# A change to a kernel

A Trainium2 kernel in raw Bass. Each change is traced through the code before it is run; then its result is given, and at the end why.

## The inputs

From the reference program:

~~~python
kernel_name = 'mk_gnn_preln_d1_gnn_r8_b86b4c'
_drawn_inputs = setup_inputs
def setup_inputs(seed: int=0):
    np.random.seed(seed)
    _w = jnp.asarray
    def _rec_inputs():
        import jax
        import jax.numpy as jnp
        _gk = jax.random.key(seed)
        x = -0.000202 + 1 * jax.random.normal(jax.random.fold_in(_gk, 1), (12500, 64), jnp.float32)
        src = jax.random.randint(jax.random.fold_in(_gk, 2), (400000,), 0, 12500, jnp.int32)
        dst = jax.random.randint(jax.random.fold_in(_gk, 3), (400000,), 0, 12500, jnp.int32)
        _o = jnp.argsort(dst, stable=True)
        src = src[_o]
        dst = dst[_o]
        return (x, src, dst)
    x, src, dst = _rec_inputs()
    def _L0_gnn_setup():
        import jax, jax.numpy as jnp
        import numpy as np
        N = 12500
        E = 150000
        D = 64
        L = 3
        key = jax.random.key(seed)
        ks = jax.random.split(key, 8)
        s = 1.0 / np.float32(np.sqrt(D))
        x = jax.random.normal(ks[0], (N, D), jnp.float32)
        edge_index = jax.random.randint(ks[1], (2, E), 0, N, dtype=jnp.int32)
        W1 = jax.random.normal(ks[2], (L, D, D), jnp.float32) * s
        b1 = jnp.zeros((L, D), jnp.float32)
        W2 = jax.random.normal(ks[3], (L, D, D), jnp.float32) * s
        b2 = jnp.zeros((L, D), jnp.float32)
        Wf = jax.random.normal(ks[4], (D, D), jnp.float32) * s
        bf = jnp.zeros((D,), jnp.float32)
        return {'x': x, 'edge_index': edge_index, 'W1': W1, 'b1': b1, 'W2': W2, 'b2': b2, 'Wf': Wf, 'bf': bf}
    _L0_gnn_all = _L0_gnn_setup()
    _L0_gnn_in = {k: v for k, v in _L0_gnn_all.items() if k in ('W1', 'b1', 'W2', 'b2', 'Wf', 'bf')}
    del _L0_gnn_all
    return {'x': x, 'src': src, 'dst': dst, 'L0_gnn_W1': _L0_gnn_in['W1'], 'L0_gnn_b1': _L0_gnn_in['b1'], 'L0_gnn_W2': _L0_gnn_in['W2'], 'L0_gnn_b2': _L0_gnn_in['b2'], 'L0_gnn_Wf': _L0_gnn_in['Wf'], 'L0_gnn_bf': _L0_gnn_in['bf']}
def setup_inputs(seed=0):
    import zlib
    import numpy as np
    out = dict(_drawn_inputs(seed))
    spreads = {'L0_gnn_b1': (0.0, 0.1), 'L0_gnn_b2': (0.0, 0.1), 'L0_gnn_bf': (0.0, 2.0)}
    factors = {'x': 119.276}
    for name, (base, spread) in spreads.items():
        noise = np.random.default_rng([zlib.crc32(name.encode()), seed]).standard_normal(out[name].shape)
        drawn = base * np.exp(spread * noise) if base else spread * noise
        out[name] = jnp.asarray(drawn.astype(out[name].dtype))
    for name, factor in factors.items():
        out[name] = (out[name] * factor).astype(out[name].dtype)
    return out
~~~

## The kernel

This version passes the check below. Parts that the changes do not touch are left out, as marked.

~~~python
from contextlib import ExitStack
import numpy as np
import concourse.bass as bass
from concourse import mybir
from concourse.alu_op_type import AluOpType as ALU
F32, F16, F8 = mybir.dt.float32, mybir.dt.float16, mybir.dt.float8e4
I32, U16, U8 = mybir.dt.int32, mybir.dt.uint16, mybir.dt.uint8
ACT = mybir.ActivationFunctionType
AX = mybir.AxisListType
ds = bass.ds
P = 128
N, D, L, E = 12500, 64, 3, 400000
KT = -(-N // P)
NP = KT * P
TAIL = N - (KT - 1) * P
GN = 4
HALF = NP // 2
HALF_T = KT // 2
HI = P // GN
LO = HALF // HI
TG = P // GN
MAIN, OVER = 128, 64
WIN = MAIN + OVER
GRAN = 16
ROWS = E // GRAN
FAN = 32
TOP = -(-ROWS // FAN)
LAST_START = ROWS - WIN // GRAN
WT = -(-KT * TG // P)
PAIRS = TG // 2
TRIO = 3
WAVE = 4
MAINS = 2 * WAVE
WKEYS = WAVE * TRIO
BATCH = 2
KINDS = 3
KEYS = KINDS * PAIRS * TRIO
NIBBLE = 16
COUNT_UNIT = 2.0 ** -9
LO_BITS = 9
PK = 100
PC = E // PK
ROUND = 12582912.0
BIG = 1 << 24
HOTS = 4
PSLOTS = 3
BUILD = KT // 2
TB = PAIRS // BATCH
IB = 2 * TB
TW = PAIRS // WAVE
IW = 2 * TW
WB = WAVE // BATCH
KEEP_LAG = 2
WITH = LO + 2
NB = 448
SBB = 4
SBC = NB * SBB
SBH = SBC // 2
SBT = SBC // P
SB = NP // SBC
CK = 7
CH = KT // CK
RING = 4
WIDE = 2
SLOT_LOADS = [len(range(s, CH, RING)) for s in range(RING)]
ORDER = [c for c in range(CH) if c % SB < SB - 1] + [SB - 1, CH - 1]
EARLY = CH - 2
EARLY_PEAKS = 2 * (SB - 1)
SCALED = 2.0 ** 10
SCALED_LIMIT = 2.0 ** 15
EPS = 1e-5
LN_SUM_TO_MEAN = 1.0 / D
def gnn_kernel(nc, x, src, dst, W1, b1, W2, b2, Wf, bf, out):
    ctx = ExitStack()
    with ctx:
        def sb(name, shape, dt):
            return ctx.enter_context(nc.sbuf_tensor(name, shape, dt))
        def sem(name):
            return ctx.enter_context(nc.semaphore(name))
        def scratch(name, shape, dt):
            return nc.dram_tensor(name, shape, dt, kind="Internal").ap()
# ... lines 82 to 90 left out
        hT = sb("hT", [P, NP], F32)
        msg = sb("msg", [P, KT, D], F32)
        parts = sb("parts", [P, KT, P], F16)
# ... lines 94 to 101 left out
        ident16 = sb("ident16", [P, P], F16)
        ones = sb("ones", [P, P], F32)
        ones16 = sb("ones16", [P, 2], F16)
        iota = sb("iota", [P, LO], F16)
        node_i = sb("node_i", [P, WT], I32)
        node = sb("node", [P, WT], F32)
        node_hi = sb("node_hi", [P, WT], F32)
        cnt = sb("cnt", [P, WT], F32)
        row = sb("row", [P, WT], F32)
        row_i = sb("row_i", [P, WT], I32)
# ... lines 112 to 119 left out
        ARENA = 95232
        arena = sb("arena", [P, ARENA], U8)
        def view(at, shape, dt, rows=P):
            size = {F32: 4, I32: 4, F16: 2, U8: 1}[dt]
            n = size * int(np.prod(shape))
            assert at % 4 == 0 and at + n <= ARENA
            v = arena[0:rows, at:at + n].bitcast(dt)
            if len(shape) == 2:
                v = v.rearrange("p (a b) -> p a b", a=shape[0])
            if len(shape) == 3:
                v = v.rearrange("p (a b c) -> p a b c", a=shape[0], b=shape[1])
            return v, at + n
        dst_t, at = view(0, [PC], I32, PK)
        src_t, at = view(at, [PC], I32, PK)
        pa, at = view(at, [PC], F32, PK)
        pb, at = view(at, [PC], F32, PK)
        pc, at = view(at, [PC], I32, PK)
        firsts, at = view(at, [ROWS // PK], I32, PK)
        first_i, at = view(at, [TOP], I32, 1)
        first_f, at = view(at, [TOP], F32, 1)
        keys, at = view(0, [4 * WT, KEYS], F16)
        win, end = view(at, [WT, WIN], I32)
        win_row, end = view(end, [WT, WIN], I32)
        win_rowf = win_row.bitcast(F32)
        fan, end = view(end, [WT, FAN], I32)
        fan_f, _ = view(at, [WT, FAN], F32)
        compare, _ = view(at, [TOP], F32)
        col_key, end = view(ARENA - 2 * KINDS * WT * 2 * P, [WT, 2 * P], F16)
        row_key, end = view(end, [WT, 2 * P], F16)
        weight, end = view(end, [WT, 2 * P], F16)
        assert end <= ARENA
        hot_c, at = view(at, [HOTS, WKEYS, WITH], F16)
        hot_r, at = view(at, [HOTS, WKEYS, P], F16)
        stage, at = view(at, [2 * TG, LO], U8)
        key_now = sb("key_now", [P, 2, KEYS, 2], F16)
# ... lines 155 to 157 left out
        row_edges, _ = view(ARENA - 2 * BUILD * IB * 2 * BATCH, [BUILD * IB, 2 * BATCH], F16)
        ring, at = view(0, [RING, CK * SBH], U8)
        spread, at = view(at, [WIDE, 2, CK * SBH], U8)
        zP, at = view(at, [SBC], F32)
        U, at = view(at, [SBC], F32, D)
        hN, at = view(at, [SBC], F32, D)
        V, at = view(at, [SBC], F32, D)
        x_t, at = view(at, [SBT, D], F32)
        out_t, at = view(at, [SBT, D], F32)
        tile_h, at = view(0, [D], F32)
        tile_agg, at = view(at, [D], F32)
        tile_x, at = view(at, [D], F32)
        tile_z, at = view(at, [D], F32)
        tile_hn, at = view(at, [D], F32)
        tile_m, at = view(at, [D], F32)
        zT_g, at = view(at, [P], F32, D)
        uT_g, at = view(at, [P], F32, D)
        hT_g, at = view(at, [P], F32, D)
        vT_g, at = view(at, [P], F32, D)
        e_dst, at = view(at, [1], I32)
        e_src, at = view(at, [1], I32)
        e_to, at = view(at, [1], I32)
        e_srcf, at = view(at, [1], F32)
        e_seen, at = view(at, [1], F32)
        e_msg, at = view(at, [D], F32)
        e_agg, at = view(at, [D], F32)
        e_diag, at = view(at, [P], F32)
        e_same, at = view(at, [P], F32)
        e_before, at = view(at, [P], F32)
        below, at = view(at, [P], F32)
        ps = ctx.enter_context(nc.psum_tensor("ps", [P, 8, 512], F32))
        s = {n: sem(n) for n in (
            "dst_loaded", "src_loaded", "x_loaded", "weights_loaded", "constants_made", "pad_made", "x_padded",
            "firsts_made", "firsts_stored", "tops_loaded", "tops_cast", "tops_spread",
            "packed_made", "packed_stored", "rows_found", "fans_gathered", "starts_found", "windows_gathered",
            "vector_chain", "variance_made", "root_made", "h0_made", "h0_stored", "h0_turned", "h0_kept", "h_zeroed",
            "keys_made", "keys_turned", "keys_kept", "keys_copied", "overs_copied", "rows_made", "hots_made", "overs_weighted", "inverses_made", "batch_multiplied", "batch_kept",
            "counts_stored_0", "counts_stored_1",
            "h_copied", "hidden0_done", "hidden0_kept", "message0_done", "message_kept",
            "peak_found", "peak_made", "peak_shared", "scale_made", "upper_made", "parts_made",
# ... lines 198 to 202 left out
            "tensor", "scalar", "vector", "loaded", "stored", "zeros_made", "agg_cleared", "below_made")}
        es = [{n: sem(f"edges_{n}_{l}") for n in (
            "dst_loaded", "src_loaded", "messages", "sums", "vector", "tensor", "added")} for l in range(L)]
        counts_loaded = [sem(f"counts_loaded_{r}") for r in range(RING)]
        counts_stored = [s["counts_stored_0"], s["counts_stored_1"]]
        chain = [0]
        def link(ins, eng):
            chain[0] += 1
            ins.then_inc(s["vector_chain"], 1)
            eng.wait_ge(s["vector_chain"], chain[0])
        passed = {e: sem(f"waits_passed_{e}") for e in ("sync", "scalar", "tensor", "gpsimd")}
        def wait_alone(eng, semaphore, value):
            eng.wait_ge(semaphore, value)
            if not isinstance(value, int):
                eng.sem_inc(passed[{"SP": "sync", "Activation": "scalar", "PE": "tensor", "Pool": "gpsimd"}[eng.engine.name]], 1)
        TILE_SIGNALS = {"tensor": [3] + [6] * (L - 1) + [4], "scalar": [2] + [4] * (L - 1) + [3],
                        "vector": [2] + [3] * (L - 1) + [3], "loaded": [16] + [32] * (L - 1) + [48],
                        "stored": [16] + [32] * (L - 1) + [16]}
        EDGE_CHUNKS = E // P
        def tiles_before(kind, l, t):
            each = TILE_SIGNALS[kind]
            return t * each[l + 1] + KT * sum(each[:l + 1])
        def general(eng, tile, edges):
            eng.wait_ge(s["verdict"], 1)
            fine = eng.value_load(good_i[0:1, 0:1], min_val=0, max_val=1)
            with eng.If(fine < 1):
                for l in range(-1, L):
                    if tile is not None:
                        with eng.Fori(0, KT - 1) as i:
                            tile(l, i)
                        tile(l, KT - 1)
                    if edges is not None and l < L - 1:
                        edges(l + 1)
        block = ctx.enter_context(nc.Block())
        @block.sync
        def _(sp):
            sp.dma_start(dst_t, dst.rearrange("(p c) -> p c", p=PK)).then_inc(s["dst_loaded"], 16)
            sp.dma_start(src_t, src.rearrange("(p c) -> p c", p=PK)).then_inc(s["src_loaded"], 16)
            weights = [(W1s[0:D], W1.rearrange("l k m -> k l m")), (W1s[D:P], W1.rearrange("l k m -> k l m")),
                       (W2s[:], W2.rearrange("l k m -> k l m")), (Wfs[:], Wf), (b1s[:], b1.rearrange("l d -> d l")),
# ... lines 243 to 259 left out
            sp.wait_ge(s["h0_made"], 1)
            sp.dma_start(h0_dram.rearrange("(k p) d -> p k d", p=P), msg[:]).then_inc(s["h0_stored"], 16)
            with sp.Fori(0, BUILD) as i:
                for u in range(2):
                    wait_alone(sp, s["batch_kept"], i * IB + (u + 1) * TB)
                    sp.dma_start(counts_dram[ds(i * 2 + u, 1)].rearrange("k g p n -> p (k g) n"),
                                 stage[:, u * TG:(u + 1) * TG, :]).then_inc(counts_stored[u], 16)
            sp.wait_ge(counts_stored[0], 16 * BUILD)
            sp.wait_ge(counts_stored[1], 16 * BUILD)
            def load_stretch(sbase, l, first):
                g = sbase + l * SB
                for c in range(CH):
                    r = c % RING
# ... lines 273 to 327 left out
            def edges(l):
                sp.wait_ge(gs["stored"], tiles_before("stored", l, 0))
                sp.wait_ge(gs["zeros_made"], 1)
                sp.dma_start(agg_dram.rearrange("(k p) d -> p k d", p=P), msg[:]).then_inc(gs["agg_cleared"], 16)
                sp.wait_ge(gs["agg_cleared"], 16 * (l + 1))
                with sp.Fori(0, EDGE_CHUNKS) as c:
                    sp.dma_start(e_dst, dst[ds(c * P, P)].unsqueeze(1)).then_inc(es[l]["dst_loaded"], 16)
                    sp.dma_start(e_src, src[ds(c * P, P)].unsqueeze(1)).then_inc(es[l]["src_loaded"], 16)
                    wait_alone(sp, es[l]["added"], c * 16 + 16)
            general(sp, tile, edges)
        @block.gpsimd
        def _(pool):
            nc.gpsimd.memset(msg[:, KT - 1, :], 0.0).then_inc(s["x_padded"], 1)
            pool.wait_ge(s["x_padded"], 1)
            pool.dma_start(msg[:, 0:KT - 1, :], x[0:(KT - 1) * P, :].rearrange("(k p) d -> p k d", p=P)).then_inc(
                s["x_loaded"], 16)
            pool.dma_start(msg[0:TAIL, KT - 1, :], x[(KT - 1) * P:N, :]).then_inc(s["x_loaded"], 16)
            nc.gpsimd.memset(pad_i[:], BIG).then_inc(s["pad_made"], 1)
            nc.gpsimd.memset(ones16[:], 1.0).then_inc(s["constants_made"], 1)
            nc.gpsimd.memset(ones[:], 1.0).then_inc(s["constants_made"], 1)
            nc.gpsimd.iota(iota[:], pattern=[[1, LO]], base=0, channel_multiplier=0,
                           allow_small_or_imprecise_dtypes=True).then_inc(s["constants_made"], 1)
            nc.gpsimd.iota(node_i[:], pattern=[[GN * P, WT]], base=0, channel_multiplier=GN).then_inc(
                s["constants_made"], 1)
            pool.wait_ge(s["constants_made"], 4)
            nc.gpsimd.affine_select(out=ident[:], in_=ones[:], compare_op=ALU.is_equal, fill=0.0, base=0,
                                    pattern=[[-1, P]], channel_multiplier=1).then_inc(s["constants_made"], 1)
            pool.wait_ge(s["constants_made"], 5)
            nc.gpsimd.tensor_copy(ident16[:], ident[:]).then_inc(s["constants_made"], 1)
            pool.wait_ge(s["constants_made"], 6)
            nc.gpsimd.memset(hT[D:P, :], 0.0).then_inc(s["h_zeroed"], 1)
            pool.wait_ge(s["h_zeroed"], 1)
            pool.wait_ge(s["rows_found"], 1)
            pool.wait_ge(s["firsts_stored"], 32)
            for t in range(WT):
                pool.indirect_dma_start(fan[:, t, :], None, firsts_dram.rearrange("(r f) -> r f", f=FAN),
                                        bass.IndirectOffsetOnAxis(ap=row_i[:, t:t + 1], axis=0)).then_inc(
                    s["fans_gathered"], 16)
            pool.wait_ge(s["starts_found"], 1)
            pool.wait_ge(s["packed_stored"], 16)
            for t in range(WT):
                pool.indirect_dma_start(win[:, t, :], None, packed_dram.rearrange("(r f) -> r f", f=GRAN),
                                        bass.IndirectOffsetOnAxis(ap=start_i[:, t:t + 1], axis=0)).then_inc(
                    s["windows_gathered"], 16)
            pool.wait_ge(s["h0_kept"], -(-KT // 4))
            pool.wait_ge(s["keys_kept"], WT)
            def copy_keys(i, u, first):
                if not first:
                    pool.wait_ge(s["hots_made"], ((i - 1) * 2 + u + 1) * TW)
                tile_keys = keys[:, ds(i * 2 + u, 1), :].rearrange("p a k -> p (a k)")
                nc.gpsimd.tensor_copy(key_now[:, u, :, :], tile_keys.unsqueeze(2).to_broadcast([P, KEYS, 2])).then_inc(
                    s["keys_copied"], 1)
                if not first:
                    pool.wait_ge(s["overs_weighted"], ((i - 1) * 2 + u + 1) * TB)
                weights = tile_keys[:, 2 * PAIRS * TRIO:].rearrange("p (b c) -> p b c", c=WKEYS)[:, :, MAINS:WKEYS]
                nc.gpsimd.tensor_copy(over_weight[:, u, :, :], weights).then_inc(s["overs_copied"], 1)
            def prepare(i, first):
                if not first:
                    pool.wait_ge(s["hidden0_done"], i)
                nc.gpsimd.tensor_copy(hS[:], hT[0:D, ds(i * 2 * P, 2 * P)]).then_inc(s["h_copied"], 1)
                for q in range(IW):
                    u, slot = q // TW, q % HOTS
                    if q % TW == 0:
                        wait_alone(pool, s["keys_copied"], i * 2 + u + 1)
                    if not first or q >= HOTS:
                        wait_alone(pool, s["batch_multiplied"], i * IB + (q - HOTS + 1) * WB)
# ... lines 394 to 422 left out
            def edges(l):
                if l == 0:
                    nc.gpsimd.affine_select(out=below, in_=ones[:], compare_op=ALU.is_gt, fill=0.0, base=0,
                                            pattern=[[-1, P]], channel_multiplier=1).then_inc(gs["below_made"], 1)
                with pool.Fori(0, EDGE_CHUNKS) as c:
                    wait_alone(pool, es[l]["dst_loaded"], c * 16 + 16)
                    pool.indirect_dma_start(e_msg, None, m_dram, bass.IndirectOffsetOnAxis(ap=e_dst, axis=0)).then_inc(
                        es[l]["messages"], 16)
                    wait_alone(pool, es[l]["src_loaded"], c * 16 + 16)
                    pool.indirect_dma_start(e_agg, None, agg_dram, bass.IndirectOffsetOnAxis(ap=e_src, axis=0)).then_inc(
                        es[l]["sums"], 16)
                    wait_alone(pool, es[l]["vector"], c * 7 + 7)
                    pool.indirect_dma_start(agg_dram, bass.IndirectOffsetOnAxis(ap=e_to, axis=0), e_agg, None,
                                            bounds_check=NP - 1, oob_is_err=False).then_inc(es[l]["added"], 16)
            general(pool, None, edges)
        @block.vector
        def _(dve):
            v = nc.vector
            dve.wait_ge(s["dst_loaded"], 16)
            v.tensor_copy(firsts, dst_t.rearrange("p (c g) -> p c g", g=GRAN)[:, :, 0]).then_inc(s["firsts_made"], 1)
            dve.wait_ge(s["src_loaded"], 16)
            link(v.tensor_scalar(pa, src_t, 1.0 / LO, -0.5 + 1.0 / 1024, ALU.mult, ALU.add), dve)
            link(v.tensor_scalar(pb, pa, ROUND, ROUND, ALU.add, ALU.subtract), dve)
            link(v.scalar_tensor_tensor(pc, pb, -float(LO), src_t, ALU.mult, ALU.add), dve)
            link(v.tensor_scalar(pa, src_t, float(HALF), HI - 0.5, ALU.is_ge, ALU.mult), dve)
            link(v.tensor_tensor(pb, pb, pa, ALU.subtract), dve)
            link(v.scalar_tensor_tensor(pa, dst_t, float(HI), pb, ALU.mult, ALU.add), dve)
            link(v.tensor_scalar(dst_t, pa, float(1 << LO_BITS), None, ALU.mult), dve)
            v.tensor_tensor(pc, dst_t, pc, ALU.bitwise_or).then_inc(s["packed_made"], 1)
            dve.wait_ge(s["constants_made"], 4)
            link(v.tensor_copy(node[:], node_i[:]), dve)
            link(v.tensor_scalar(node_hi[:], node[:], float(HI), None, ALU.mult), dve)
            dve.wait_ge(s["tops_loaded"], 16)
            v.tensor_copy(first_f, first_i).then_inc(s["tops_cast"], 1)
            dve.wait_ge(s["tops_spread"], 1)
            dve.wait_ge(s["packed_stored"], 16)
            half = TOP // 2
            tops = ps[:, 0:2, 0:half]
            comp = compare.rearrange("p (a b) -> p a b", a=2)
            for t in range(WT):
                link(v.tensor_scalar(comp, tops, node[:, t:t + 1], None, ALU.is_lt), dve)
                link(v.tensor_reduce(cnt[:, t:t + 1], comp, AX.XY, ALU.add), dve)
            link(v.tensor_scalar(row[:], cnt[:], -1.0, 0.0, ALU.add, ALU.max), dve)
            v.tensor_copy(row_i[:], row[:]).then_inc(s["rows_found"], 1)
            dve.wait_ge(s["x_loaded"], 32)
            sq = parts[:].rearrange("p k c -> p (k c)").bitcast(F32).rearrange("p (k d) -> p k d", d=D)
            mean, var, inv, tmp = (stat[:, j, :] for j in range(4))
            def wide(a):
                return a.unsqueeze(2).to_broadcast([P, KT, D])
            link(v.tensor_reduce(mean, msg[:], AX.X, ALU.add), dve)
            link(v.tensor_scalar(mean, mean, LN_SUM_TO_MEAN, None, ALU.mult), dve)
            link(v.tensor_tensor(msg[:], msg[:], wide(mean), ALU.subtract), dve)
            link(v.tensor_tensor(sq, msg[:], msg[:], ALU.mult), dve)
            link(v.tensor_reduce(var, sq, AX.X, ALU.add), dve)
            v.tensor_scalar(var, var, LN_SUM_TO_MEAN, EPS, ALU.mult, ALU.add).then_inc(s["variance_made"], 1)
            dve.wait_ge(s["root_made"], 1)
            link(v.reciprocal(inv, inv), dve)
            link(v.tensor_tensor(tmp, inv, inv, ALU.mult), dve)
            link(v.tensor_tensor(tmp, tmp, var, ALU.mult), dve)
            link(v.tensor_scalar(tmp, tmp, -0.5, 1.5, ALU.mult, ALU.add), dve)
            link(v.tensor_tensor(inv, inv, tmp, ALU.mult), dve)
            v.scalar_tensor_tensor(msg[:], msg[:], 0.0, wide(inv), ALU.max, ALU.mult).then_inc(s["h0_made"], 1)
            dve.wait_ge(s["fans_gathered"], 16 * WT)
            nodes = node[:].unsqueeze(2).to_broadcast([P, WT, FAN])
            link(v.tensor_tensor(fan_f, fan, nodes, ALU.is_lt), dve)
            link(v.tensor_reduce(cnt[:], fan_f, AX.X, ALU.add), dve)
            link(v.tensor_scalar(cnt[:], cnt[:], -1.0, 0.0, ALU.add, ALU.max), dve)
            link(v.scalar_tensor_tensor(row[:], row[:], float(FAN), cnt[:], ALU.mult, ALU.add), dve)
            v.tensor_scalar(start_i[:], row[:], float(LAST_START), None, ALU.min).then_inc(s["starts_found"], 1)
            dve.wait_ge(s["windows_gathered"], 16 * WT)
            link(v.tensor_scalar(win_row, win, LO_BITS, None, ALU.arith_shift_right), dve)
            link(v.tensor_scalar(win, win, (1 << LO_BITS) - 1, None, ALU.bitwise_and), dve)
            link(v.tensor_tensor(win_rowf, win_row, node_hi[:].unsqueeze(2).to_broadcast([P, WT, WIN]),
                                 ALU.subtract), dve)
            link(v.tensor_scalar(row_key[:, :, 0:WIN], win_rowf, float(P), -1.0, ALU.min, ALU.max), dve)
            link(v.tensor_scalar(win_rowf, win, float(1 << (LO_BITS - 1)), NIBBLE - 1.0, ALU.is_ge, ALU.mult), dve)
            link(v.tensor_scalar(weight[:, :, 0:WIN], win_rowf, 1.0, None, ALU.add), dve)
            link(v.tensor_scalar(win, win, (1 << (LO_BITS - 1)) - 1, None, ALU.bitwise_and), dve)
            link(v.tensor_copy(col_key[:, :, 0:WIN], win), dve)
            for key in (row_key, weight):
                link(v.tensor_copy(key[:, :, WIN:2 * P], key[:, :, MAIN:WIN]), dve)
            v.tensor_copy(col_key[:, :, WIN:2 * P], col_key[:, :, MAIN:WIN]).then_inc(s["keys_made"], 1)
            for t in range(WT):
                dve.wait_ge(s["keys_turned"], t + 1)
                bank = ps[:, 4 + t % 4, :].bitcast(F16).rearrange("p (a g) -> p a g", a=8)
                to = keys[:, 4 * t:4 * t + 4, :]
                for j in range(KINDS):
                    kind = to[:, :, j * PAIRS * TRIO:(j + 1) * PAIRS * TRIO].rearrange("p k (b c) -> p k b c", c=WKEYS)
                    v.tensor_copy(kind[:, :, :, 0:MAINS],
                                  bank[:, 2 * j, :].rearrange("p (k b c) -> p k b c", k=4, c=MAINS))
                    over = bank[:, 2 * j + 1, :].rearrange("p (k b pair two) -> p k b pair two", k=4, pair=WAVE, two=2)
                    v.tensor_copy(kind[0:OVER, :, :, MAINS:WKEYS], over[0:OVER, :, :, :, 0])
                    last = v.tensor_copy(kind[OVER:P, :, :, MAINS:WKEYS], over[OVER:P, :, :, :, 1])
                last.then_inc(s["keys_kept"], 1)
            dve.wait_ge(s["keys_kept"], WT)
            def hot_tile(i, first):
                def compare_keys(out, width, key):
                    v_shape = [P, WKEYS, width // 2, 2]
                    return v.tensor_tensor(
                        out.rearrange("p c (m two) -> p c m two", two=2),
                        iota[:, 0:width].rearrange("p (m two) -> p m two", two=2).unsqueeze(1).to_broadcast(v_shape),
                        key.unsqueeze(2).to_broadcast(v_shape), ALU.is_equal)
# ... lines 525 to 686 left out
            def edges(l):
                with dve.Fori(0, EDGE_CHUNKS) as c:
# ... lines 689 to 699 left out
                    dve.wait_ge(es[l]["vector"], c * 7 + 5)
                    v.scalar_tensor_tensor(e_to, e_seen, 65536.0, e_srcf, ALU.mult, ALU.add).then_inc(
                        es[l]["vector"], 1)
                    dve.wait_ge(es[l]["tensor"], c * 2 + 2)
                    dve.wait_ge(es[l]["sums"], c * 16 + 16)
                    v.tensor_tensor(e_agg, e_agg, ps[:, 7, 0:D], ALU.add).then_inc(es[l]["vector"], 1)
            general(dve, tile, edges)
        @block.scalar
        def _(act):
            a = nc.scalar
            act.wait_ge(s["variance_made"], 1)
            a.activation(stat[:, 2, :], stat[:, 1, :], ACT.Sqrt).then_inc(s["root_made"], 1)
            for n in range(-(-KT // 4)):
                w = min(4, KT - 4 * n) * P
                act.wait_ge(s["h0_turned"], n + 1)
                last = a.copy(hT[0:D, n * 4 * P:n * 4 * P + w], ps[0:D, 2 + n % 2, 0:w])
                last.then_inc(s["h0_kept"], 1)
            act.wait_ge(s["weights_loaded"], 16 * 8)
            def weight_overs(i, q):
                slot = q // WB % HOTS
                if q % TB == 0:
                    wait_alone(act, s["overs_copied"], i * 2 + q // TB + 1)
                if q % WB == 0:
                    wait_alone(act, s["rows_made"], i * IW + q // WB + 1)
                for n in range(q % WB * BATCH, (q % WB + 1) * BATCH):
                    rows = hot_r[:, slot, MAINS + n, :]
                    last = a.activation(rows, rows, ACT.Copy, scale=over_weight[:, q // TB, q // WB % TW, n:n + 1])
                last.then_inc(s["overs_weighted"], 1)
# ... lines 728 to 801 left out
            def tile(l, i):
                pe_before = tiles_before("tensor", l, i)
                relu, plain = ACT.Relu, ACT.Identity
                act.wait_ge(gs["tensor"], pe_before + 1)
                a.copy(zT_g, ps[0:D, 0, 0:P]).then_inc(gs["scalar"], 1)
                if l >= 0:
                    act.wait_ge(gs["tensor"], pe_before + 2)
                    a.activation(uT_g, ps[0:D, 1, 0:P], relu, bias=b1s[:, l:l + 1]).then_inc(gs["scalar"], 1)
                    act.wait_ge(gs["tensor"], pe_before + 3)
                    a.activation(hT_g, ps[0:D, 2, 0:P], plain, bias=b2s[:, l:l + 1]).then_inc(gs["scalar"], 1)
                if l < L - 1:
                    act.wait_ge(gs["tensor"], pe_before + (2 if l == -1 else 5))
                    a.activation(vT_g, ps[0:D, 4, 0:P], relu, bias=b1s[:, l + 1:l + 2]).then_inc(gs["scalar"], 1)
            general(act, tile, None)
        @block.tensor
        def _(pe):
            t = nc.tensor
            pe.wait_ge(s["constants_made"], 6)
            pe.wait_ge(s["tops_cast"], 1)
            half = TOP // 2
            for j in range(2):
                last = t.matmul(ps[:, j, 0:half], ones[0:1, :], first_f[:, j * half:(j + 1) * half], start=True, stop=True)
            last.then_inc(s["tops_spread"], 1)
            pe.wait_ge(s["h0_made"], 1)
            for n in range(-(-KT // 4)):
                if n >= 2:
                    pe.wait_ge(s["h0_kept"], n - 1)
                for j in range(min(4, KT - 4 * n)):
                    last = t.transpose(ps[0:D, 2 + n % 2, j * P:(j + 1) * P], msg[:, 4 * n + j, :], ident[:])
                last.then_inc(s["h0_turned"], 1)
            pe.wait_ge(s["keys_made"], 1)
            for n in range(WT):
                if n >= 4:
                    pe.wait_ge(s["keys_kept"], n - 3)
                bank = ps[:, 4 + n % 4, :].bitcast(F16).rearrange("p (a g) -> p a g", a=8)
                for j, key in enumerate((row_key, col_key, weight)):
                    for k in range(2):
                        last = t.transpose(bank[:, 2 * j + k, :], key[:, n, k * P:(k + 1) * P], ident16[:])
                last.then_inc(s["keys_turned"], 1)
            pe.wait_ge(s["weights_loaded"], 16 * 8)
            pe.wait_ge(s["h0_kept"], -(-KT // 4))
            pe.wait_ge(s["keys_kept"], WT)
            def multiply_tile(i, first):
                for q in range(IB):
                    hot, slot = q // WB % HOTS, q % PSLOTS
                    if q % WB == 0:
                        wait_alone(pe, s["hots_made"], i * IW + q // WB + 1)
                        wait_alone(pe, s["inverses_made"], i * IW + q // WB + 1)
                    wait_alone(pe, s["overs_weighted"], i * IB + q + 1)
                    if q >= PSLOTS:
                        wait_alone(pe, s["batch_kept"], i * IB + q - PSLOTS + 1)
                    elif not first:
                        before = max(k for k in range(IB) if k % PSLOTS == slot)
# ... lines 855 to 964 left out
            def edges(l):
                with pe.Fori(0, EDGE_CHUNKS) as c:
                    wait_alone(pe, es[l]["vector"], c * 7 + 2)
                    t.matmul(ps[:, 6, 0:P], ones[:], e_diag, start=True, stop=True).then_inc(es[l]["tensor"], 1)
                    wait_alone(pe, es[l]["vector"], c * 7 + 3)
                    wait_alone(pe, es[l]["messages"], c * 16 + 16)
                    t.matmul(ps[:, 7, 0:D], e_same, e_msg, start=True, stop=True).then_inc(es[l]["tensor"], 1)
            general(pe, tile, edges)
_INS = ["x", "src", "dst", "L0_gnn_W1", "L0_gnn_b1", "L0_gnn_W2", "L0_gnn_b2", "L0_gnn_Wf", "L0_gnn_bf"]
def kernel(**inputs):
# ... lines 975 to 980 left out
    for name in _INS:
        a = _np.ascontiguousarray(inputs[name])
        arrays[f"in_{name}_dram"] = a
        args.append(nc.dram_tensor(f"in_{name}_dram", a.shape, _mybir.dt.from_np(a.dtype), kind="ExternalInput").ap())
    args.append(nc.dram_tensor("out_dram", (N, D), _mybir.dt.float32, kind="ExternalOutput").ap())
# ... lines 986 to 989 left out
~~~

## The check

Each version is built for the chip and then run in the instruction-level simulator with its race detector on. The run must end, and the outputs must be finite and agree with the reference within bounds. A version can fail by a data race, a semaphore race, a deadlock, NaN or inf, wrong values, a read of memory that it has not written, or a refusal by the build. The simulator fills memory that was never written with NaN and refuses most reads of bytes that still belong to an earlier tile. The race detector takes semaphore waits and drains, with what follows from them, as order. Queue order serves between TensorE's matmuls and transposes, except in the row-tile case below; on another engine it does not order a compute instruction's write after an earlier compute instruction's read, whatever the distance. It also counts as data races, when nothing orders them, two engines on one PSUM bank and 32-partition quadrant, reads included; two matmuls from different row tiles of one tiling mode into one bank and quadrant; and two Pool instructions in which different Q7 cores both read or both write the same 16 partitions, the cores being counted from each operand's start partition. A wait on an engine's compute instruction covers its earlier compute instructions. Most reads of SBUF or PSUM bytes last written under another tensor's name are refused, padding included.

## Change 1, to the kernel above

~~~diff
--- before.py
+++ after.py
@@ -23,10 +23,11 @@
 WIN = MAIN + OVER
 GRAN = 16
 ROWS = E // GRAN
-FAN = 32
+FAN = 128
 TOP = -(-ROWS // FAN)
 LAST_START = ROWS - WIN // GRAN
 WT = -(-KT * TG // P)
+KG = 5
 PAIRS = TG // 2
 TRIO = 3
 WAVE = 4
@@ -137,13 +138,13 @@
         firsts, at = view(at, [ROWS // PK], I32, PK)
         first_i, at = view(at, [TOP], I32, 1)
         first_f, at = view(at, [TOP], F32, 1)
-        keys, at = view(0, [4 * WT, KEYS], F16)
+        keys, at = view(0, [KINDS, 4 * WT, KEYS // KINDS], F16)
         win, end = view(at, [WT, WIN], I32)
         win_row, end = view(end, [WT, WIN], I32)
         win_rowf = win_row.bitcast(F32)
-        fan, end = view(end, [WT, FAN], I32)
-        fan_f, _ = view(at, [WT, FAN], F32)
-        compare, _ = view(at, [TOP], F32)
+        fan = hT[:, 0:WT * FAN].bitcast(I32).rearrange("p (t f) -> p t f", f=FAN)
+        compare = hT[:, 0:WT * TOP].rearrange("p (t f) -> p t f", f=TOP)
+        compare_fan = hT[:, WT * FAN:2 * WT * FAN].rearrange("p (t f) -> p t f", f=FAN)
         col_key, end = view(ARENA - 2 * KINDS * WT * 2 * P, [WT, 2 * P], F16)
         row_key, end = view(end, [WT, 2 * P], F16)
         weight, end = view(end, [WT, 2 * P], F16)
@@ -189,9 +190,10 @@
         s = {n: sem(n) for n in (
             "dst_loaded", "src_loaded", "x_loaded", "weights_loaded", "constants_made", "pad_made", "x_padded",
             "firsts_made", "firsts_stored", "tops_loaded", "tops_cast", "tops_spread",
-            "packed_made", "packed_stored", "rows_found", "fans_gathered", "starts_found", "windows_gathered",
+            "packed_made", "packed_stored", "rows_found", "fans_gathered", "starts_found",
             "vector_chain", "variance_made", "root_made", "h0_made", "h0_stored", "h0_turned", "h0_kept", "h_zeroed",
-            "keys_made", "keys_turned", "keys_kept", "keys_copied", "overs_copied", "rows_made", "hots_made", "overs_weighted", "inverses_made", "batch_multiplied", "batch_kept",
+            "quotients_made", "x_centred", "squares_made", "columns_found", "columns_kept",
+            "keys_made", "keys_turned", "mains_kept", "overs_kept", "keys_copied", "overs_copied", "rows_made", "hots_made", "overs_weighted", "inverses_made", "batch_multiplied", "batch_kept",
             "counts_stored_0", "counts_stored_1",
             "h_copied", "hidden0_done", "hidden0_kept", "message0_done", "message_kept",
             "peak_found", "peak_made", "peak_shared", "scale_made", "upper_made", "parts_made",
@@ -203,6 +205,7 @@
             "tensor", "scalar", "vector", "loaded", "stored", "zeros_made", "agg_cleared", "below_made")}
         es = [{n: sem(f"edges_{n}_{l}") for n in (
             "dst_loaded", "src_loaded", "messages", "sums", "vector", "tensor", "added")} for l in range(L)]
+        windows_gathered = [sem(f"windows_gathered_{n}") for n in range(WT // KG)]
         counts_loaded = [sem(f"counts_loaded_{r}") for r in range(RING)]
         counts_stored = [s["counts_stored_0"], s["counts_stored_1"]]
         chain = [0]
@@ -233,6 +236,12 @@
                         tile(l, KT - 1)
                     if edges is not None and l < L - 1:
                         edges(l + 1)
+        def key_bank(n):
+            banks = ps[:, 4 + 2 * (n % 2):6 + 2 * (n % 2), :].rearrange("p two n -> p (two n)").bitcast(F16).rearrange(
+                "p (two n) -> p two n", two=2)
+            return banks[:, :, 0:KINDS * P].rearrange("p two (j g) -> p two j g", g=P)
+        def key_rows(n):
+            return keys[:, :, 4 * n:4 * n + 4, :].rearrange("p j k (b c) -> p j (k b) c", c=WKEYS)
         block = ctx.enter_context(nc.Block())
         @block.sync
         def _(sp):
@@ -337,11 +346,6 @@
             general(sp, tile, edges)
         @block.gpsimd
         def _(pool):
-            nc.gpsimd.memset(msg[:, KT - 1, :], 0.0).then_inc(s["x_padded"], 1)
-            pool.wait_ge(s["x_padded"], 1)
-            pool.dma_start(msg[:, 0:KT - 1, :], x[0:(KT - 1) * P, :].rearrange("(k p) d -> p k d", p=P)).then_inc(
-                s["x_loaded"], 16)
-            pool.dma_start(msg[0:TAIL, KT - 1, :], x[(KT - 1) * P:N, :]).then_inc(s["x_loaded"], 16)
             nc.gpsimd.memset(pad_i[:], BIG).then_inc(s["pad_made"], 1)
             nc.gpsimd.memset(ones16[:], 1.0).then_inc(s["constants_made"], 1)
             nc.gpsimd.memset(ones[:], 1.0).then_inc(s["constants_made"], 1)
@@ -355,8 +359,12 @@
             pool.wait_ge(s["constants_made"], 5)
             nc.gpsimd.tensor_copy(ident16[:], ident[:]).then_inc(s["constants_made"], 1)
             pool.wait_ge(s["constants_made"], 6)
-            nc.gpsimd.memset(hT[D:P, :], 0.0).then_inc(s["h_zeroed"], 1)
-            pool.wait_ge(s["h_zeroed"], 1)
+            pool.wait_ge(s["tops_loaded"], 16)
+            nc.gpsimd.memset(msg[:, KT - 1, :], 0.0).then_inc(s["x_padded"], 1)
+            pool.wait_ge(s["x_padded"], 1)
+            pool.dma_start(msg[:, 0:KT - 1, :], x[0:(KT - 1) * P, :].rearrange("(k p) d -> p k d", p=P)).then_inc(
+                s["x_loaded"], 16)
+            pool.dma_start(msg[0:TAIL, KT - 1, :], x[(KT - 1) * P:N, :]).then_inc(s["x_loaded"], 16)
             pool.wait_ge(s["rows_found"], 1)
             pool.wait_ge(s["firsts_stored"], 32)
             for t in range(WT):
@@ -368,18 +376,23 @@
             for t in range(WT):
                 pool.indirect_dma_start(win[:, t, :], None, packed_dram.rearrange("(r f) -> r f", f=GRAN),
                                         bass.IndirectOffsetOnAxis(ap=start_i[:, t:t + 1], axis=0)).then_inc(
-                    s["windows_gathered"], 16)
+                    windows_gathered[t // KG], 16)
+            nc.gpsimd.memset(hT[D:P, :], 0.0).then_inc(s["h_zeroed"], 1)
+            pool.wait_ge(s["h_zeroed"], 1)
             pool.wait_ge(s["h0_kept"], -(-KT // 4))
-            pool.wait_ge(s["keys_kept"], WT)
+            pool.wait_ge(s["mains_kept"], WT)
+            pool.wait_ge(s["overs_kept"], WT)
             def copy_keys(i, u, first):
                 if not first:
                     pool.wait_ge(s["hots_made"], ((i - 1) * 2 + u + 1) * TW)
-                tile_keys = keys[:, ds(i * 2 + u, 1), :].rearrange("p a k -> p (a k)")
-                nc.gpsimd.tensor_copy(key_now[:, u, :, :], tile_keys.unsqueeze(2).to_broadcast([P, KEYS, 2])).then_inc(
+                tile_keys = keys[:, :, ds(i * 2 + u, 1), :].rearrange("p j a k -> p j (a k)")
+                nc.gpsimd.tensor_copy(
+                    key_now[:, u, :, :].rearrange("p (j k) two -> p j k two", j=KINDS),
+                    tile_keys.unsqueeze(3).to_broadcast([P, KINDS, KEYS // KINDS, 2])).then_inc(
                     s["keys_copied"], 1)
                 if not first:
                     pool.wait_ge(s["overs_weighted"], ((i - 1) * 2 + u + 1) * TB)
-                weights = tile_keys[:, 2 * PAIRS * TRIO:].rearrange("p (b c) -> p b c", c=WKEYS)[:, :, MAINS:WKEYS]
+                weights = tile_keys[:, 2, :].rearrange("p (b c) -> p b c", c=WKEYS)[:, :, MAINS:WKEYS]
                 nc.gpsimd.tensor_copy(over_weight[:, u, :, :], weights).then_inc(s["overs_copied"], 1)
             def prepare(i, first):
                 if not first:
@@ -440,8 +453,19 @@
             v = nc.vector
             dve.wait_ge(s["dst_loaded"], 16)
             v.tensor_copy(firsts, dst_t.rearrange("p (c g) -> p c g", g=GRAN)[:, :, 0]).then_inc(s["firsts_made"], 1)
-            dve.wait_ge(s["src_loaded"], 16)
-            link(v.tensor_scalar(pa, src_t, 1.0 / LO, -0.5 + 1.0 / 1024, ALU.mult, ALU.add), dve)
+            dve.wait_ge(s["constants_made"], 4)
+            link(v.tensor_copy(node[:], node_i[:]), dve)
+            link(v.tensor_scalar(node_hi[:], node[:], float(HI), None, ALU.mult), dve)
+            dve.wait_ge(s["tops_loaded"], 16)
+            v.tensor_copy(first_f, first_i).then_inc(s["tops_cast"], 1)
+            dve.wait_ge(s["tops_spread"], 1)
+            shape = [P, WT, TOP]
+            link(v.tensor_tensor(compare, ps[:, 0, 0:TOP].unsqueeze(1).to_broadcast(shape),
+                                 node[:].unsqueeze(2).to_broadcast(shape), ALU.is_lt), dve)
+            link(v.tensor_reduce(cnt[:], compare, AX.X, ALU.add), dve)
+            link(v.tensor_scalar(row[:], cnt[:], -1.0, 0.0, ALU.add, ALU.max), dve)
+            v.tensor_copy(row_i[:], row[:]).then_inc(s["rows_found"], 1)
+            dve.wait_ge(s["quotients_made"], 1)
             link(v.tensor_scalar(pb, pa, ROUND, ROUND, ALU.add, ALU.subtract), dve)
             link(v.scalar_tensor_tensor(pc, pb, -float(LO), src_t, ALU.mult, ALU.add), dve)
             link(v.tensor_scalar(pa, src_t, float(HALF), HI - 0.5, ALU.is_ge, ALU.mult), dve)
@@ -449,21 +473,13 @@
             link(v.scalar_tensor_tensor(pa, dst_t, float(HI), pb, ALU.mult, ALU.add), dve)
             link(v.tensor_scalar(dst_t, pa, float(1 << LO_BITS), None, ALU.mult), dve)
             v.tensor_tensor(pc, dst_t, pc, ALU.bitwise_or).then_inc(s["packed_made"], 1)
-            dve.wait_ge(s["constants_made"], 4)
-            link(v.tensor_copy(node[:], node_i[:]), dve)
-            link(v.tensor_scalar(node_hi[:], node[:], float(HI), None, ALU.mult), dve)
-            dve.wait_ge(s["tops_loaded"], 16)
-            v.tensor_copy(first_f, first_i).then_inc(s["tops_cast"], 1)
-            dve.wait_ge(s["tops_spread"], 1)
-            dve.wait_ge(s["packed_stored"], 16)
-            half = TOP // 2
-            tops = ps[:, 0:2, 0:half]
-            comp = compare.rearrange("p (a b) -> p a b", a=2)
-            for t in range(WT):
-                link(v.tensor_scalar(comp, tops, node[:, t:t + 1], None, ALU.is_lt), dve)
-                link(v.tensor_reduce(cnt[:, t:t + 1], comp, AX.XY, ALU.add), dve)
-            link(v.tensor_scalar(row[:], cnt[:], -1.0, 0.0, ALU.add, ALU.max), dve)
-            v.tensor_copy(row_i[:], row[:]).then_inc(s["rows_found"], 1)
+            dve.wait_ge(s["fans_gathered"], 16 * WT)
+            nodes = node[:].unsqueeze(2).to_broadcast([P, WT, FAN])
+            link(v.tensor_tensor(compare_fan, fan, nodes, ALU.is_lt), dve)
+            link(v.tensor_reduce(cnt[:], compare_fan, AX.X, ALU.add), dve)
+            link(v.tensor_scalar(cnt[:], cnt[:], -1.0, 0.0, ALU.add, ALU.max), dve)
+            link(v.scalar_tensor_tensor(row[:], row[:], float(FAN), cnt[:], ALU.mult, ALU.add), dve)
+            v.tensor_scalar(start_i[:], row[:], float(LAST_START), None, ALU.min).then_inc(s["starts_found"], 1)
             dve.wait_ge(s["x_loaded"], 32)
             sq = parts[:].rearrange("p k c -> p (k c)").bitcast(F32).rearrange("p (k d) -> p k d", d=D)
             mean, var, inv, tmp = (stat[:, j, :] for j in range(4))
@@ -471,8 +487,8 @@
                 return a.unsqueeze(2).to_broadcast([P, KT, D])
             link(v.tensor_reduce(mean, msg[:], AX.X, ALU.add), dve)
             link(v.tensor_scalar(mean, mean, LN_SUM_TO_MEAN, None, ALU.mult), dve)
-            link(v.tensor_tensor(msg[:], msg[:], wide(mean), ALU.subtract), dve)
-            link(v.tensor_tensor(sq, msg[:], msg[:], ALU.mult), dve)
+            v.tensor_tensor(msg[:], msg[:], wide(mean), ALU.subtract).then_inc(s["x_centred"], 1)
+            dve.wait_ge(s["squares_made"], 1)
             link(v.tensor_reduce(var, sq, AX.X, ALU.add), dve)
             v.tensor_scalar(var, var, LN_SUM_TO_MEAN, EPS, ALU.mult, ALU.add).then_inc(s["variance_made"], 1)
             dve.wait_ge(s["root_made"], 1)
@@ -482,39 +498,34 @@
             link(v.tensor_scalar(tmp, tmp, -0.5, 1.5, ALU.mult, ALU.add), dve)
             link(v.tensor_tensor(inv, inv, tmp, ALU.mult), dve)
             v.scalar_tensor_tensor(msg[:], msg[:], 0.0, wide(inv), ALU.max, ALU.mult).then_inc(s["h0_made"], 1)
-            dve.wait_ge(s["fans_gathered"], 16 * WT)
-            nodes = node[:].unsqueeze(2).to_broadcast([P, WT, FAN])
-            link(v.tensor_tensor(fan_f, fan, nodes, ALU.is_lt), dve)
-            link(v.tensor_reduce(cnt[:], fan_f, AX.X, ALU.add), dve)
-            link(v.tensor_scalar(cnt[:], cnt[:], -1.0, 0.0, ALU.add, ALU.max), dve)
-            link(v.scalar_tensor_tensor(row[:], row[:], float(FAN), cnt[:], ALU.mult, ALU.add), dve)
-            v.tensor_scalar(start_i[:], row[:], float(LAST_START), None, ALU.min).then_inc(s["starts_found"], 1)
-            dve.wait_ge(s["windows_gathered"], 16 * WT)
-            link(v.tensor_scalar(win_row, win, LO_BITS, None, ALU.arith_shift_right), dve)
-            link(v.tensor_scalar(win, win, (1 << LO_BITS) - 1, None, ALU.bitwise_and), dve)
-            link(v.tensor_tensor(win_rowf, win_row, node_hi[:].unsqueeze(2).to_broadcast([P, WT, WIN]),
-                                 ALU.subtract), dve)
-            link(v.tensor_scalar(row_key[:, :, 0:WIN], win_rowf, float(P), -1.0, ALU.min, ALU.max), dve)
-            link(v.tensor_scalar(win_rowf, win, float(1 << (LO_BITS - 1)), NIBBLE - 1.0, ALU.is_ge, ALU.mult), dve)
-            link(v.tensor_scalar(weight[:, :, 0:WIN], win_rowf, 1.0, None, ALU.add), dve)
-            link(v.tensor_scalar(win, win, (1 << (LO_BITS - 1)) - 1, None, ALU.bitwise_and), dve)
-            link(v.tensor_copy(col_key[:, :, 0:WIN], win), dve)
-            for key in (row_key, weight):
-                link(v.tensor_copy(key[:, :, WIN:2 * P], key[:, :, MAIN:WIN]), dve)
-            v.tensor_copy(col_key[:, :, WIN:2 * P], col_key[:, :, MAIN:WIN]).then_inc(s["keys_made"], 1)
-            for t in range(WT):
-                dve.wait_ge(s["keys_turned"], t + 1)
-                bank = ps[:, 4 + t % 4, :].bitcast(F16).rearrange("p (a g) -> p a g", a=8)
-                to = keys[:, 4 * t:4 * t + 4, :]
-                for j in range(KINDS):
-                    kind = to[:, :, j * PAIRS * TRIO:(j + 1) * PAIRS * TRIO].rearrange("p k (b c) -> p k b c", c=WKEYS)
-                    v.tensor_copy(kind[:, :, :, 0:MAINS],
-                                  bank[:, 2 * j, :].rearrange("p (k b c) -> p k b c", k=4, c=MAINS))
-                    over = bank[:, 2 * j + 1, :].rearrange("p (k b pair two) -> p k b pair two", k=4, pair=WAVE, two=2)
-                    v.tensor_copy(kind[0:OVER, :, :, MAINS:WKEYS], over[0:OVER, :, :, :, 0])
-                    last = v.tensor_copy(kind[OVER:P, :, :, MAINS:WKEYS], over[OVER:P, :, :, :, 1])
-                last.then_inc(s["keys_kept"], 1)
-            dve.wait_ge(s["keys_kept"], WT)
+            def make_keys(n):
+                t = slice(n * KG, (n + 1) * KG)
+                dve.wait_ge(windows_gathered[n], 16 * KG)
+                link(v.tensor_scalar(win_row[:, t, :], win[:, t, :], LO_BITS, None, ALU.arith_shift_right), dve)
+                link(v.tensor_scalar(win[:, t, :], win[:, t, :], (1 << LO_BITS) - 1, None, ALU.bitwise_and), dve)
+                v.tensor_scalar(weight[:, t, 0:WIN], win[:, t, :], float(1 << (LO_BITS - 1)), NIBBLE - 1.0, ALU.is_ge,
+                                ALU.mult)
+                link(v.tensor_tensor(win_rowf[:, t, :], win_row[:, t, :],
+                                     node_hi[:, t].unsqueeze(2).to_broadcast([P, KG, WIN]), ALU.subtract), dve)
+                v.tensor_scalar(win[:, t, :], win[:, t, :], (1 << (LO_BITS - 1)) - 1, None, ALU.bitwise_and).then_inc(
+                    s["columns_found"], 1)
+                link(v.tensor_scalar(weight[:, t, 0:WIN], weight[:, t, 0:WIN], 1.0, None, ALU.add), dve)
+                link(v.tensor_scalar(row_key[:, t, 0:WIN], win_rowf[:, t, :], float(P), -1.0, ALU.min, ALU.max), dve)
+                v.tensor_copy(row_key[:, t, WIN:2 * P], row_key[:, t, MAIN:WIN])
+                v.tensor_copy(weight[:, t, WIN:2 * P], weight[:, t, MAIN:WIN]).then_inc(s["keys_made"], 1)
+            def keep_overs(n):
+                dve.wait_ge(s["keys_turned"], n + 1)
+                over = key_bank(n)[:, 1, :, :].rearrange("p j (b pair two) -> p j b pair two", pair=WAVE, two=2)
+                to = key_rows(n)[:, :, :, MAINS:WKEYS]
+                v.tensor_copy(to[0:OVER], over[0:OVER, :, :, :, 0])
+                v.tensor_copy(to[OVER:P], over[OVER:P, :, :, :, 1]).then_inc(s["overs_kept"], 1)
+            for n in range(WT // KG):
+                make_keys(n)
+                for m in range((n - 1) * KG if n else 0, n * KG):
+                    keep_overs(m)
+            for m in range(WT - KG, WT):
+                keep_overs(m)
+            dve.wait_ge(s["overs_kept"], WT)
             def hot_tile(i, first):
                 def compare_keys(out, width, key):
                     v_shape = [P, WKEYS, width // 2, 2]
@@ -707,13 +718,32 @@
         @block.scalar
         def _(act):
             a = nc.scalar
+            act.wait_ge(s["src_loaded"], 16)
+            a.activation(pa, src_t, ACT.Copy, scale=1.0 / LO, bias=-0.5 + 1.0 / 1024).then_inc(s["quotients_made"], 1)
+            act.wait_ge(s["x_centred"], 1)
+            a.activation(parts[:].rearrange("p k c -> p (k c)").bitcast(F32).rearrange("p (k d) -> p k d", d=D), msg[:],
+                         ACT.Square).then_inc(s["squares_made"], 1)
             act.wait_ge(s["variance_made"], 1)
             a.activation(stat[:, 2, :], stat[:, 1, :], ACT.Sqrt).then_inc(s["root_made"], 1)
-            for n in range(-(-KT // 4)):
+            def keep_mains(n):
+                act.wait_ge(s["keys_turned"], n + 1)
+                a.copy(key_rows(n)[:, :, :, 0:MAINS],
+                       key_bank(n)[:, 0, :, :].rearrange("p j (b c) -> p j b c", c=MAINS)).then_inc(s["mains_kept"], 1)
+            turns = -(-KT // 4)
+            for n in range(turns):
                 w = min(4, KT - 4 * n) * P
                 act.wait_ge(s["h0_turned"], n + 1)
-                last = a.copy(hT[0:D, n * 4 * P:n * 4 * P + w], ps[0:D, 2 + n % 2, 0:w])
-                last.then_inc(s["h0_kept"], 1)
+                a.copy(hT[0:D, n * 4 * P:n * 4 * P + w], ps[0:D, 2 + n % 2, 0:w]).then_inc(s["h0_kept"], 1)
+                if n % KG == 1:
+                    m = n // KG
+                    t = slice(m * KG, (m + 1) * KG)
+                    act.wait_ge(s["columns_found"], m + 1)
+                    a.copy(col_key[:, t, 0:WIN], win[:, t, :])
+                    a.copy(col_key[:, t, WIN:2 * P], win[:, t, MAIN:WIN]).then_inc(s["columns_kept"], 1)
+                if n >= KG:
+                    keep_mains(n - KG)
+            for n in range(turns - KG, WT):
+                keep_mains(n)
             act.wait_ge(s["weights_loaded"], 16 * 8)
             def weight_overs(i, q):
                 slot = q // WB % HOTS
@@ -818,29 +848,33 @@
             t = nc.tensor
             pe.wait_ge(s["constants_made"], 6)
             pe.wait_ge(s["tops_cast"], 1)
-            half = TOP // 2
-            for j in range(2):
-                last = t.matmul(ps[:, j, 0:half], ones[0:1, :], first_f[:, j * half:(j + 1) * half], start=True, stop=True)
-            last.then_inc(s["tops_spread"], 1)
+            t.matmul(ps[:, 0, 0:TOP], ones[0:1, :], first_f, start=True, stop=True).then_inc(s["tops_spread"], 1)
             pe.wait_ge(s["h0_made"], 1)
-            for n in range(-(-KT // 4)):
+            turns = -(-KT // 4)
+            def turn_keys(n):
+                pe.wait_ge(s["keys_made"], n // KG + 1)
+                pe.wait_ge(s["columns_kept"], n // KG + 1)
+                if n >= 2:
+                    pe.wait_ge(s["mains_kept"], n - 1)
+                    pe.wait_ge(s["overs_kept"], n - 1)
+                for j, key in enumerate((row_key, col_key, weight)):
+                    for k in range(2):
+                        last = t.transpose(key_bank(n)[:, k, j, :], key[:, n, k * P:(k + 1) * P], ident16[:])
+                last.then_inc(s["keys_turned"], 1)
+            for n in range(turns):
                 if n >= 2:
                     pe.wait_ge(s["h0_kept"], n - 1)
                 for j in range(min(4, KT - 4 * n)):
                     last = t.transpose(ps[0:D, 2 + n % 2, j * P:(j + 1) * P], msg[:, 4 * n + j, :], ident[:])
                 last.then_inc(s["h0_turned"], 1)
-            pe.wait_ge(s["keys_made"], 1)
-            for n in range(WT):
-                if n >= 4:
-                    pe.wait_ge(s["keys_kept"], n - 3)
-                bank = ps[:, 4 + n % 4, :].bitcast(F16).rearrange("p (a g) -> p a g", a=8)
-                for j, key in enumerate((row_key, col_key, weight)):
-                    for k in range(2):
-                        last = t.transpose(bank[:, 2 * j + k, :], key[:, n, k * P:(k + 1) * P], ident16[:])
-                last.then_inc(s["keys_turned"], 1)
+                if n >= KG:
+                    turn_keys(n - KG)
+            for n in range(turns - KG, WT):
+                turn_keys(n)
             pe.wait_ge(s["weights_loaded"], 16 * 8)
             pe.wait_ge(s["h0_kept"], -(-KT // 4))
-            pe.wait_ge(s["keys_kept"], WT)
+            pe.wait_ge(s["mains_kept"], WT)
+            pe.wait_ge(s["overs_kept"], WT)
             def multiply_tile(i, first):
                 for q in range(IB):
                     hot, slot = q // WB % HOTS, q % PSLOTS
~~~

### Trace

**Step 1. The hunks in order.**
- Constants: `FAN` 32→128, so `TOP` = ceil(25000/128) = 196; new `KG = 5`.
- Views: `keys` becomes `[3, 100, 48]`; `fan`, `compare` and `compare_fan` move into `hT`.
- Semaphores: `windows_gathered` splits into five; `keys_kept` splits into `mains_kept` and `overs_kept`; `quotients_made`, `x_centred`, `squares_made`, `columns_found` and `columns_kept` are new.
- Helpers `key_bank` (banks 4-5 or 6-7) and `key_rows`.
- Pool: `msg` memset and x loads move after `tops_loaded`; the `hT[D:P]` memset moves after the window gathers; `copy_keys` is reshaped.
- Vector: top search first, then packing and fan search; squares go to ScalarE; key making runs in five groups, with the over copies between them.
- Scalar: quotients, squares, `col_key` and main copies.
- Tensor: one top matmul; key transposes interleave with the h0 transposes.

**Step 2. Top search.** The matmul writes `ps[:, 0, 0:196]`, 784 bytes of bank 0, within one bank. Vector waits `tops_spread`. `compare` has one PSUM input and one SBUF input, which VectorE allows, and shape [128, 25, 196]. It occupies `hT` columns 0..4899. Could the fan gather overwrite it during the reduce? The reduce is linked, and Pool waits `rows_found`, which comes later. Closed.

**Step 3. Fan search in hT.** `fan` covers columns 0..3199 and `compare_fan` 3200..6399, within 12544. Vector waits for 16*25 on `fans_gathered`, and both operations are linked before `starts_found`. Pool waits `starts_found` before zeroing `hT[D:P]`. Scalar writes `hT[0:D]` only after `h0_turned`, which follows `h0_made`, later than the fan reads. All views carry the name `hT`. Closed. The padding stores of `firsts_dram` are in left-out lines and are not guessed.

**Step 4. Packing and LayerNorm.** Scalar makes `pa` after `src_loaded`, and vector waits `quotients_made` before reading `pa`. The squares wait `x_centred`, and vector waits `squares_made`. The removed vector wait on `packed_stored` protected the arena `compare`, which now lies in `hT`. Window gathers still wait `packed_stored` and `firsts_stored`. These orders hold.

**Step 5. PSUM key banks.** For n=0, half 0 is bank 4 and half 1 is bank 5; n=1 uses 6 and 7; n=2 returns to 4 and 5. Each half holds 384 fp16, or 768 bytes. Scalar reads only half 0 and vector only half 1, so the two readers use different banks. Tensor at n=2 waits `mains_kept` and `overs_kept` ≥ 1. At n=24 it waits ≥ 23, which covers n=22, the previous user. Closed by those waits.

**Step 6. Arena bytes of the key buffers.**
- `keys`: 3*100*48*2 = 28800, so 0..28800.
- `win`: 25*192*4 = 19200, so 28800..48000.
- `win_row`: 48000..67200, 768 bytes per t, 3840 per group.
- `col_key` starts at 95232 - 2*3*25*256 = 56832 and ends at 69632, 512 bytes per t, 2560 per group.
- `row_key`: 69632..82432; `weight`: 82432..95232.

`win_row` and `col_key` share 56832..67200. The old code wrote `col_key` last, after every use of `win_row`. Does the grouped order still keep them apart?

**Step 7. Groups against each other.** `win_row` group 2 covers 55680..59520, group 3 covers 59520..63360, group 4 covers 63360..67200. `col_key` group 0 covers 56832..59392, group 1 covers 59392..61952, group 2 covers 61952..64512, group 3 covers 64512..67072. Shared bytes therefore include:
- `win_row` group 2 with `col_key` group 1: 59392..59520, the first 64 elements of `col_key` at t=5.
- `win_row` group 3 with `col_key` group 2: 61952..63360.
- `win_row` group 4 with all of `col_key` group 3.

**Step 8. First trips on vector.** n=0 runs `make_keys(0)` and no over copy. n=1 runs `make_keys(1)`, then `keep_overs` 0..4, the last waiting `keys_turned` ≥ 5. n=2 then runs `make_keys(2)`, whose first operation writes `win_row[:, 10:15, :]`. Group 0 of `col_key` is turned by then, so that overlap closes through `keys_turned`. Group 1 needs a separate look.

**Step 9. Group 1 followed.** Scalar writes it at its n=6, after `columns_found` ≥ 2. Tensor issues `turn_keys(4)` at its n=9, after `h0_kept` ≥ 8, so scalar's n=6 copies are complete before `keys_turned` reaches 5. Vector's write of `win_row` t=14 (58752..59520) thus lands on a finished `col_key` t=5.

Its reader is `turn_keys(5)`, issued at tensor's n=10. It waits `keys_made` ≥ 2, `columns_kept` ≥ 2, `mains_kept` ≥ 4 and `overs_kept` ≥ 4, plus the h0 waits. None comes from `make_keys(2)` or later. In the other direction, `make_keys(2)` waits only through `keys_turned` ≥ 5 and `windows_gathered[2]` ≥ 80; `turn_keys(5)` is the sixth increment. Nothing orders the TensorE read with the VectorE write to 59392..59520. This is a race on every schedule.

**Step 10. Later groups.** `make_keys(3)` follows `keys_turned` ≥ 10, while `turn_keys(10)` still has to read 61952 onward. `make_keys(4)` follows `keys_turned` ≥ 15 and covers the `col_key` group that `turn_keys(15..19)` reads. Scalar wrote that group at n=16, before tensor's n=19 turn. The same unordered pairs recur, and wrong columns follow wherever the write comes first.

**Step 11. Remaining places.** In `make_keys`, the first `weight` write is followed by a linked subtract before its reread, and the `row_key` fill is linked before its tail copy. Scalar reads `win` after `columns_found`, the last change to that group. `copy_keys` has matching shapes [128, 3, 48, 2] and waits for both kept counts. No earlier fault appears.

**Step 12. Weighing.** The unordered `win_row` write against the transpose of `col_key` t=5 is certain and precedes any output comparison. Wrong column keys are a consequence that would be seen later. The forecast is a data race in SBUF between VectorE and TensorE.

Verdict before the run: it fails with a data race (chance of passing: 4 in 100).

### Result

The version failed with a data race.

~~~text
RaceCondition: Single-core race (core 0)
WRITE(arena) without proper synchronization with prior op READ(arena) which is PE instruction #78, but this WRITE is only synchronized with PE instructions through #71.
Prior Instruction I-4254 :  PE Matmult out=[dt.float16@ps_set+6272:[[8192, 128], [1, 128]]] in=[dt.float16@ident16_set:[[128, 128], [1, 128]], dt.float16@arena_set+29696:[[47616, 128], [1, 128]]] start_tensor_calc=True stop_tensor_calc=True is_transpose=True tile_size=(128, 128) tile_position=(0, 0) 
Current Instruction I-1367 : DVE TensorScalarPtr wait:S[windows_gathered_2]>=80 out=[dt.int32@arena_set+13920:[[23808, 128], [1, 960]]] in=[dt.int32@arena_set+9120:[[23808, 128], [1, 960]], 9] op0=AluOpType.arith_shift_right reverse0=False op1=AluOpType.bypass reverse1=False apply_transpose=False is_tensor_scalar_addr=False is_scalar_tensor_tensor=False is_tensor_tensor_scan=False negate_second_output=False  update:S[vector_chain]++1
~~~

## Trying a fix

Step 9 found it: the DVE write at `arena_set+13920` (int32, bytes 55680..59520) is `win_row` group 2; the PE read at `arena_set+29696` (float16, byte 59392) is `col_key` t=5 in `turn_keys(5)`. Separate bytes also cure step 10's pairs, without more waits.

~~~diff
--- before.py
+++ after.py
@@ -141,5 +141,6 @@
         keys, at = view(0, [KINDS, 4 * WT, KEYS // KINDS], F16)
         win, end = view(at, [WT, WIN], I32)
-        win_row, end = view(end, [WT, WIN], I32)
+        win_row = parts[:].rearrange("p k c -> p (k c)").bitcast(I32)[:, 0:WT * WIN].rearrange(
+            "p (t f) -> p t f", f=WIN)
         win_rowf = win_row.bitcast(F32)
         fan = hT[:, 0:WT * FAN].bitcast(I32).rearrange("p (t f) -> p t f", f=FAN)
~~~

`win_row` takes 19200 of the 25088 bytes of `parts`, whose squares are reduced by a linked operation before `make_keys` begins, and only VectorE touches it. `win` then ends at 48000, below `col_key` at 56832, so every group's overlap is gone and no wait or allocation is added. The remaining risks are an early use of `parts` in left-out lines, unlikely before the keys are made, and a later fault that this race hid. Chance of passing: 80 in 100.

The patched version failed with a data race.

~~~text
RaceCondition: Single-core race (core 0)
WRITE(arena) without proper synchronization with prior op READ(arena) which is Pool instruction #706, but this WRITE is only synchronized with Pool instructions through #705. The current op is SDMA packets on HWDGE queue of SP (qSPDynamicHW) engines 0,1,2,3,4,5,6,7,8,9,10,11,12,13,14,15 (#114 on engine 0).
Prior Instruction I-1063 :  PL TensorCopy out=[dt.float16@key_now_set+288:[[576, 128], [1, 288]]] in=[dt.float16@arena_set:R[Pool_tmp_1070][[47616, 128], [4800, 3], [1, 48], [0, 2]]]  update:S[keys_copied]++1
Current Instruction I-102 :  SP DMACopy out=[dt.uint8@arena_set+6272:[[95232, 128], [896, 7], [1, 896]]] in=[dt.uint8@counts_dram_set+5619712:[[6272, 128], [802816, 7], [1, 896]]] queue=qSPDynamicHW mode=Copy oob_is_err=True cce_op=AluOpType.bypass single_packet=False ant_dge_precooked=True  update:S[counts_loaded_1]+=16
~~~

### A second try, on top of the first

The first fault is gone; one it hid shows. The DMA (Current line) fills ring slot 1, bytes 6272..12544. The Prior line is `copy_keys` with u=1 (`key_now` offset 288 = `KEYS` * 2). Copies that VectorE consumes are ordered before `counts_stored`, so likely this is the unused prefetch with i = `BUILD`, row 99. In the old `keys` layout row 99 lay at 28512..28800, past the ring's end, 25088. Change 1's `[KINDS, 4 * WT, KEYS // KINDS]` puts its first kind at 9504..9600 (slot 1) and its second at 19104..19200 (slot 3). The main copies need that layout, so SP must wait for the tail. Two copies for each of i = 0..49 give 100 increments, and `overs_copied` covers both reads of each prefetch, before any slot is loaded.

~~~diff
--- before.py
+++ after.py
@@ -277,4 +277,5 @@
             sp.wait_ge(counts_stored[0], 16 * BUILD)
             sp.wait_ge(counts_stored[1], 16 * BUILD)
+            sp.wait_ge(s["overs_copied"], 2 * BUILD + 2)
             def load_stretch(sbase, l, first):
                 g = sbase + l * SB
~~~

Pool's last copy of over weights follows its last key copy, so one wait orders every read of `keys` before every ring load. Its own wait, `overs_weighted` ≥ 98 * 8 = 784, is exactly what the build supplies, so no circle appears. The main risk is the total of 100, which rests on left-out calls: fewer would deadlock, though the unconsumed u=1 copy and the 100 rows support it. A further hidden fault is possible. Chance of passing: 82 in 100.

The patched version passed the check.

The run confirms that both races are gone and that waiting for 100 `overs_copied` increments neither hangs nor races; the patched version was not run on a chip. The patch cures both faults. Who makes the last copies was a guess at left-out lines. It gives up overlap between the first ring loads and Pool's last copies. If those are unused, skipping them in their left-out caller would serve in place of the wait; any wait for 100 of the copies, on whatever engine, would have to go with them, or it would never be met.

## Why change 1 failed

The deciding rule, from the check, is that accesses by different engines to shared bytes, at least one of them a write, need an order that rests on semaphore waits. The Trainium skill's architecture page says that engines run in parallel and synchronize only through semaphores, and calls unsynced access a real hazard. Before the change, each `win_row` use preceded the `col_key` copy, ordered by `vector_chain`, and TensorE waited `keys_made`. A chip could turn overwritten column keys (not run).

The second fault falls under the same rule, applied to a DMA: its write needs an order after a Pool read of the same bytes. `counts_stored` does not follow Pool's last reads of `keys`. Before the change the last rows lay beyond the ring, so the ring loads needed no wait for those reads; the kind-major layout moved two of their three kinds into it.

The trace in hindsight. The forecast was right. Step 9 decided it; steps 6 and 7 give the right bytes.

Step 4 is false where it says that the `packed_stored` wait "protected the arena `compare`". Old `compare` was 28800..31928, outside `pc` at 64000..80000. The wait ordered the old `fan` gather, 67200..70400, after the store.

Step 10's later overlaps are real by the code, but no run reported them; the patched version lacks them. The trace missed one more pair of this kind, inside group 4: `win_row` t=24 and `col_key` t=20 share 67072..67200, and ScalarE writes `col_key` after `columns_found`, which does not wait for VectorE's later read of `win_rowf` for `row_key`. No run reported it either, and the first patch removes it.

The trace missed a second fault, which the first one hid. Step 11 checked the shapes and waits of `copy_keys` but not where the kind-major `keys` puts rows 98 and 99: 9408..9600 and 19008..19200, inside `ring` (0..25088). Formerly they were at 28224..28800. The patched version orders those reads before `load_stretch`; the callers that make them are left out.

To carry over. When a one-shot pass over aliased views is split into groups overlapping a consumer, compare each group's write bytes with the later buffer's ranges still unread, and check that the semaphore count waited on covers those reads. When a layout changes inside an arena, recompute where its last rows fall against every later view, prefetched rows included.
